# A change to a kernel

A Trainium2 kernel in raw Bass. Each change is traced through the code before it is run; then its result is given, and at the end why.

## The inputs

From the reference program:

~~~python
kernel_name = 'mk_decoder_preln_d1_seqx_r4_0616a1'
~~~

The reference program's inputs, by name, type and shape:

~~~text
x: float32 [32, 128, 512]
ctx_2048: float32 [32, 128, 512]
L0_attn_Wq: float32 [512, 512]
L0_attn_Wk: float32 [512, 512]
L0_attn_Wv: float32 [512, 512]
L0_attn_Wo: float32 [512, 512]
L0_attn_lq1: float32 [16]
L0_attn_lk1: float32 [16]
L0_attn_lq2: float32 [16]
L0_attn_lk2: float32 [16]
L0_xattn_Wq: float32 [128, 128]
L0_xattn_bq: float32 [128]
L0_xattn_Wk: float32 [128, 128]
L0_xattn_bk: float32 [128]
L0_xattn_Wv: float32 [128, 128]
L0_xattn_bv: float32 [128]
L0_xattn_Wo: float32 [128, 128]
L0_xattn_bo: float32 [128]
L0_ffn_gate_w: float32 [512, 32]
L0_ffn_w_gate: float32 [32, 512, 352]
L0_ffn_w_up: float32 [32, 512, 352]
L0_ffn_w_down: float32 [32, 352, 512]
L0_ffn_sw_gate: float32 [512, 704]
L0_ffn_sw_up: float32 [512, 704]
L0_ffn_sw_down: float32 [704, 512]
~~~

## The kernel

This version passes the check below. Parts that the changes do not touch are left out, as marked.

~~~python
# ... lines 1 to 3 stand in the diff
from concourse import mybir
from contextlib import ExitStack
NB = 32
BLK = 256
NBLK = 127
ROOM = 4096
NROW = 32 * ROOM
LAMBDA_INIT = 0.8 - 0.6 * math.exp(-0.3 * 12)
BIG = 3.0e38
C_ID, C_TRI, C_ONE, C_SEL, C_COS, C_SIN, C_MSK, C_AB, C_BI = 0, 128, 256, 384, 512, 1024, 1536, 1664, 1667
C_BA = C_BI + 1
# ... lines 15 to 22 stand in the diff
NX, NO, NC = 3, 4, 4
RE, X_SV, X_SG, X_TOK = 80, 0, 32, 64
NTOK = NB * 128
FAR = 1.0e6
f32, f32r, bf16, i32 = mybir.dt.float32, mybir.dt.float32r, mybir.dt.bfloat16, mybir.dt.int32
ALU, ACT, AX = mybir.AluOpType, mybir.ActivationFunctionType, mybir.AxisListType
def weave(rounds, *gens):
    count = [0] * len(gens)
    for k in range(1, rounds + 1):
        for i, (g, n) in enumerate(gens):
            while count[i] * rounds < k * (n or rounds):
                count[i] += 1
                next(g, None)
    for g, n in gens:
        if n is None:
            drain(g)
# ... lines 39 to 41 left out
def chain(*gens):
    for g in gens:
        yield from g
def rest(n):
    for _ in range(n):
        yield
def none(*_):
    return iter(())
def first_part(chain_a, prep, front, attend, tail, post_a, post_b, load_x=none, load_c=none, zero=none):
    for b in range(4):
        load_x(b)
    load_c(0)
# ... lines 54 to 72 stand in the diff
ITEMS = ([("s", n, s, s) for n in range(PRE) for s in range(2)] +
         [("m", b, i, b + 2) for b in range(NBLK) for i in range(2)] +
         [("s", n, s, NBLK + 2 + s) for n in range(PRE, NB) for s in range(2)])
# ... lines 76 to 78 left out
        self.last = {}
# ... lines 80 to 121 left out
def second_part(land, split, fetch, s1, s2, s3, s4, table, places):
# ... lines 123 to 145 left out
    for n in range(N + 1):
# ... lines 147 to 165 left out
        if n < N:
# ... lines 167 to 173 left out
            s2(n)
        for _ in range(3):
            next(spl, None)
        if n >= 1:
# ... lines 178 to 189 stand in the diff
    top = ExitStack()
    with top:
        def sb(stack, name, shape, dt=f32):
            return stack.enter_context(nc.sbuf_tensor(name, shape, dt))
        S = {n: top.enter_context(nc.semaphore("s_" + n)) for n in SIGNALS}
        XS = nc.dram_tensor("xs_sorted", (NROW, 512), f32, kind="Internal").ap()
        XE = nc.dram_tensor("xs_beside", (NROW, RE), f32, kind="Internal").ap()
        ps = top.enter_context(nc.psum_tensor("ps", [128, 8 * 512], f32))
        def bank(i, a=0, b=512):
            return ps[:, i * 512 + a:i * 512 + b]
        XN = nc.dram_tensor("x_normed", (NB, 128, 512), f32, kind="Internal").ap()
        AC = [nc.dram_tensor("sum_%d" % q, (NTOK + 128, 512), f32, kind="Internal").ap() for q in range(2)]
        CST = sb(top, "CST", [128, C_N])
# ... lines 203 to 209 left out
        ax = ExitStack()
        XB = sb(ax, "XB", [128, NXB, 512])
        WA = sb(ax, "WA", [128, 4, 4, 512])
        WX = sb(ax, "WX", [128, 4, 128])
        WV = sb(ax, "WV", [128, 256])
        WO = sb(ax, "WO", [128, 2, 128])
        BX = sb(ax, "BX", [128, 7])
        GW = sb(ax, "GW", [128, 4, 32])
# ... lines 218 to 228 stand in the diff
        neglam = sb(ax, "neglam", [128, 1])
        zrows = [XS[ROOM * x_:ROOM * x_ + BLK, :].rearrange("(p i) d -> p (i d)", i=2) for x_ in range(32)]
# ... lines 231 to 236 left out
        qA = sb(ax, "qA", [128, 4, 128])
        qB = sb(ax, "qB", [128, 4, 128])
        kT = sb(ax, "kT", [128, 4, 128])
        vA = sb(ax, "vA", [128, 512])
        nm = sb(ax, "nm", [128, 8])
        nb4 = sb(ax, "nb4", [128, 8])
        PA = sb(ax, "PA", [128, 8, 128])
        SU = sb(ax, "SU", [128, 32])
# ... lines 245 to 250 left out
        SQ = sb(ax, "SQ", [128, 16, 32])
        MS = sb(ax, "MS", [128, 16])
        MR = sb(ax, "MR", [128, 16])
        oT = sb(ax, "oT", [128, 4, 128])
# ... lines 255 to 257 left out
        T1 = sb(ax, "T1", [128, 2, 512])
        HI = sb(ax, "HI", [128, 2, 2, 512], f32r)
        LO = sb(ax, "LO", [128, 2, 2, 512], f32r)
        vh = sb(ax, "vh", [128, 2, 4, 8, 32])
        NM = sb(ax, "NM", [128, 4, 4])
        NT = sb(ax, "NT", [4, 512], f32r)
        ox = sb(ax, "ox", [128, 512])
        rc = sb(ax, "rc", [128, 16, 32])
# ... lines 266 to 268 left out
        x3 = sb(ax, "x3", [128, 2, 512])
# ... lines 270 to 309 left out
        YO = sb(mo, "YO", [128, NO, 512])
# ... lines 311 to 328 stand in the diff
                    m = pe.transpose(bank(b, 128 * c, 128 * c + 128), src(c), ident)
                return m
            def chain_a(b):
# ... lines 332 to 340 left out
                def proj(bk, w):
                    for ct in range(4):
                        for c in range(4):
                            m = pe.matmul(bank(bk, 128 * ct, 128 * ct + 128),
                                          WA[:, w, c, 128 * ct:128 * ct + 128], xT[:, c, :],
# ... lines 346 to 378 stand in the diff
                def turned(u):
                    pe.wait_ge(S["v_aw"], 4 * b + u + 1)
                    if u:
                        pe.wait_ge(S["v_o"], 4 * b + u)
# ... lines 383 to 414 left out
                pe.wait_ge(S["v_on"], b + 1)
                on = SQ[:, :, :].rearrange("p h d -> p (h d)")
                turn(lambda c: on[:, 128 * c:128 * c + 128], 0).then_inc(S["p_oT"], 1)
# ... lines 418 to 426 stand in the diff
                yield
                yield
                d = b % 2
                for kq in range(2):
                    src = cx[:, d, :] if kq == 0 else xm[:, :]
                    if kq == 0:
# ... lines 433 to 517 stand in the diff
                yield
                yield
# ... lines 520 to 526 stand in the diff
                m.then_inc(S["p_su"], 1)
# ... lines 528 to 541 stand in the diff
                yield
            def post_b(b):
                yield
# ... lines 545 to 555 stand in the diff
                yield
                yield
                yield
# ... lines 559 to 565 stand in the diff
                yield
# ... lines 567 to 579 stand in the diff
                return pe.matmul(out_, lh(1), rh(0), start=False, stop=last)
# ... lines 581 to 594 left out
            def s2(n):
# ... lines 596 to 649 left out
        def _(act):
            def chain_a(b):
# ... lines 652 to 657 left out
                act.activation(xT[:, :, :], bank(0), ACT.Copy).then_inc(S["a_xT"], 1)
                yield
                yield
                yield
# ... lines 662 to 671 stand in the diff
                    act.wait_ge(S["p_pv"], 4 * b)
                act.activation(vA[:, :], bank(0), ACT.Copy).then_inc(S["a_vA"], 1)
                def exps(u, part):
                    if part == 0:
                        act.wait_ge(S["v_nb"], 4 * b + u + 1)
# ... lines 677 to 683 stand in the diff
                def turned(u):
                    act.wait_ge(S["p_aw"], 4 * b + u + 1)
                    if 4 * b + u:
                        act.wait_ge(S["p_pv"], 4 * b + u)
# ... lines 688 to 720 left out
            def prep(b):
# ... lines 722 to 724 left out
                for kq in range(2):
                    yield
                    yield
# ... lines 728 to 779 stand in the diff
                yield
# ... lines 781 to 856 left out
        def _(dve):
# ... lines 858 to 866 left out
            def chain_a(b):
# ... lines 868 to 876 left out
                dve.wait_ge(S["a_qA"], b + 1)
# ... lines 878 to 889 stand in the diff
                    dve.tensor_scalar(nb4[:, :], nm[:, :], 0.25, None, ALU.mult).then_inc(S["v_nb"], 1)
                def weigh(u):
                    n = 4 * b + u
                    s1, s2 = SU[:, 8 * u:8 * u + 8:2], SU[:, 8 * u + 1:8 * u + 8:2]
# ... lines 894 to 936 left out
                dve.tensor_reduce(MS[:, :], SQ[:, :, :], AX.X, ALU.add).then_inc(S["v_ms"], 1)
# ... lines 938 to 941 left out
                dve.tensor_tensor(SQ[:, :, :], OA[:, :, :], MR[:, :].unsqueeze(2).broadcast_to([128, 16, 32]),
                                  ALU.mult).then_inc(S["v_on"], 1)
                yield
# ... lines 945 to 951 stand in the diff
                dve.wait_ge(S["v_x1"], b + 1)
                if b:
                    dve.wait_ge(S["p_r"], 4 * b)
                yield from normed(x, xm[:, :], 1, sX, b, "v_nx", "l_nx", "v_xm")
                for kq in range(2):
                    for pm in range(2):
                        w, tab, n = 2 * kq + pm, (C_COS, C_SIN)[pm], 4 * b + 2 * kq + pm + 1
# ... lines 959 to 965 stand in the diff
                    dve.wait_ge(S["v_t"], 4 * b + 2 * kq + 2)
                    dve.tensor_tensor(T1[:, 0, :], T1[:, 0, :], T1[:, 1, :], ALU.add).then_inc(S["v_tt"], 1)
                    yield
                    if kq == 0:
                        yield
# ... lines 971 to 1003 stand in the diff
                yield
                yield
                yield
                dve.wait_ge(S["p_su"], g + 1)
# ... lines 1008 to 1018 left out
                dve.tensor_tensor(on2[:, hh, :], bank(at["rc", g]), ox[:, :], ALU.mult).then_inc(S["v_on2"], 1)
# ... lines 1020 to 1025 left out
                dve.scalar_tensor_tensor(out=x, in0=bank(at["wx", b]), scalar=bo[:, 0:1], in1=x, op0=ALU.add,
                                         op1=ALU.add).then_inc(S["v_x2"], 1)
# ... lines 1028 to 1040 left out
                dve.tensor_copy(LM[:, 0:32], bank(bk, 0, 32)).then_inc(S["v_rt"], 1)
                dve.tensor_scalar(SG[:, :], bank(bk, 0, 32), -1.0, None, ALU.mult).then_inc(S["v_rt"], 1)
                groups = LM[:, 0:32].rearrange("p (g k) -> p g k", k=8)
                dve.wait_ge(S["v_rt"], r0 + 1)
                dve.tensor_reduce(G[:, 0:4], groups, AX.X, ALU.max).then_inc(S["v_rt"], 1)
# ... lines 1046 to 1050 left out
                dve.tensor_scalar(KP[:, :], G2[:, 0:4], -BIG, -1e30, ALU.not_equal, ALU.mult).then_inc(S["v_rt"], 1)
# ... lines 1052 to 1067 left out
                dve.tensor_scalar(SG[:, :], SG[:, :], 1.0, None, ALU.add).then_inc(S["v_rt"], 1)
# ... lines 1069 to 1076 left out
                dve.tensor_scalar(e3[:, d, X_SG:X_SG + 32], SG[:, :], SM[:, 0:1], None, ALU.mult).then_inc(S["v_rt"], 1)
                yield
                dve.wait_ge(S["p_rk"], b + 1)
                dve.tensor_tensor(SV[:, :], bank(at["rk", b], 0, 32), CST[:, C_BA:C_BA + 32],
                                  ALU.add).then_inc(S["v_rt"], 1)
                dve.wait_ge(S["v_rt"], r0 + 13)
                dve.tensor_tensor(e3[:, d, X_SV:X_SV + 32], SV[:, :], M[:, :], ALU.mult).then_inc(S["v_rt"], 1)
# ... lines 1084 to 1090 left out
                    yield
            dve.wait_ge(S["d_cst"], 16)
# ... lines 1093 to 1103 stand in the diff
            dve.wait_ge(S["a_le"], 1)
            dve.tensor_tensor(neglam[:, :], le[:, 1:2], le[:, 0:1], ALU.subtract).then_inc(S["v_lam"], 1)
            dve.wait_ge(S["v_lam"], 3)
            dve.tensor_scalar(neglam[:, :], neglam[:, :], -LAMBDA_INIT, None, ALU.add).then_inc(S["v_lam"], 1)
            dve.memset(G[:, :], BIG)
            dve.memset(LM[:, :], BIG)
            dve.memset(RM[:, :, :], 0.0).then_inc(S["v_pad"], 1)
            dve.wait_ge(S["p_bo"], 1)
            dve.tensor_tensor(bo[:, :], bank(7, 0, 1), BX[:, 6:7], ALU.add).then_inc(S["v_bo"], 1)
# ... lines 1113 to 1119 stand in the diff
                dve.wait_ge(S["d_xs%d" % q], 16 * NB // 2)
                dve.wait_ge(S["d_xn%d" % q], 16 * NB // 2)
# ... lines 1122 to 1267 left out
        def _(pool):
# ... lines 1269 to 1275 left out
            def chain_a(b):
                power(b, 0, sA, "v_na", "l_na")
                for k in range(28):
                    yield
                pool.wait_ge(S["v_ms"], b + 1)
                pool.tensor_scalar(MS[:, :], MS[:, :], 1.0 / 32, 1e-5, ALU.mult, ALU.add).then_inc(S["l_ms"], 1)
                pool.wait_ge(S["l_ms"], 3 * b + 1)
                pool.tensor_tensor(MR[:, :], MS[:, :], mh[:, :], ALU.pow).then_inc(S["l_ms"], 1)
                pool.wait_ge(S["l_ms"], 3 * b + 2)
                pool.tensor_scalar(MR[:, :], MR[:, :], 1.0 - LAMBDA_INIT, None, ALU.mult).then_inc(S["l_ms"], 1)
                yield from rest(7)
            def prep(b):
# ... lines 1288 to 1291 left out
                for kq in range(2):
# ... lines 1293 to 1295 left out
                    pool.wait_ge(S["a_hi"], 2 * b + kq + 1)
                    pool.tensor_tensor(LO[:, d, kq, :], T1[:, 0, :], HI[:, d, kq, :].bitcast(f32),
                                       ALU.subtract).then_inc(S["l_lo"], 1)
                    if kq == 0:
# ... lines 1300 to 1308 stand in the diff
                yield from rest(3)
            def post_b(b):
                d = b % 2
                power(b, 2, ST3[:, b, :], "v_n3", "l_n3")
# ... lines 1313 to 1347 left out
            def added(n):
# ... lines 1349 to 1354 left out
                if r == 1:
                    for e in range(PRE):
                        name, count = C.stored(e)
# ... lines 1358 to 1370 left out
            def s4(n):
                kind, a, i, k = ITEMS[n]
                if kind == "m":
                    added(n)
                    if C.row[n] == C.rows - 1:
                        for o in range(len(C.outs) - 2, len(C.outs)):
                            name, count = C.stored(o)
# ... lines 1378 to 1386 left out
        def _(sp):
            def load_x(b):
                if b >= NXB:
                    sp.wait_ge(S["v_x3"], b - NXB + 1)
                    sp.wait_ge(S["d_xs%d" % (b % 2)], 16 * ((b - NXB) // 2 + 1))
                sp.dma_start(XB[:, b % NXB, :], I["x"][b, :, :]).then_inc(S["d_x%d" % (b % NXB)], 16)
            def load_c(b):
                if b >= 2:
                    sp.wait_ge(S["p_vx"], 2 * (b - 1))
                    sp.wait_ge(S["p_r"], 4 * (b - 2) + 2)
                sp.dma_start(cx[:, b % 2, :], I["ctx"][b, :, :]).then_inc(S["d_c%d" % (b % 2)], 16)
            def zero():
                sp.wait_ge(S["l_z"], 1)
                for z in zrows:
                    sp.dma_start(z, zt[:, :]).then_inc(S["d_z"], 16)
# ... lines 1402 to 1404 left out
                for i in range(NB // 2):
                    sp.dma_start(AC[1][256 * i:256 * i + 256, :].rearrange("(p i) d -> p (i d)", i=2), zt[:, 0:1024]
                                 ).then_inc(S["d_z"], 16)
                for q in range(2):
                    sp.dma_start(AC[q][NTOK:NTOK + 128, :], zt[:, 0:512]).then_inc(S["d_z"], 16)
# ... lines 1410 to 1425 stand in the diff
                yield
                yield
                sp.wait_ge(S["v_x2"], b + 1)
# ... lines 1429 to 1438 left out
            for n, w in enumerate(("Wq", "Wk", "Wv", "Wo")):
                sp.dma_start(WA[:, n, :, :], I[w].rearrange("(c p) n -> p c n", p=128)).then_inc(S["d_w"], 16)
            sp.dma_start(WX[:, :, :], I["wx"]).then_inc(S["d_w"], 16)
            sp.dma_start(WV[:, :], I["wv"]).then_inc(S["d_w"], 16)
            sp.dma_start(WO[:, :, :], I["wo"]).then_inc(S["d_w"], 16)
# ... lines 1444 to 1453 stand in the diff
            def land(k):
                q, w = k % 2, SETS[k]
                if k >= 2:
                    sp.wait_ge(S["a_sp"], 6 * (k - 1))
                    sp.wait_ge(S["v_sp"], 6 * (k - 1))
                done = S["d_wt%d" % q]
# ... lines 1460 to 1512 left out
def constants():
    c = np.zeros((128, C_N), np.float32)
    p = np.arange(128)
    c[:, C_ID:C_ID + 128] = np.eye(128)
    c[:, C_TRI:C_TRI + 128] = p[:, None] < p[None, :]
    c[:, C_ONE:C_ONE + 128] = 1.0
    c[:, C_SEL:C_SEL + 128] = p[:, None] == (p[None, :] // 32) * 32 + 16
    inv = (np.float32(1.0) / np.float32(10000.0) ** (np.arange(0, 16, 2, dtype=np.float32) / np.float32(16))
           ).astype(np.float32)
    pos = (np.arange(512, dtype=np.float32)[:, None] * inv[None, :]).astype(np.float32)
    cos, sin = np.cos(pos).astype(np.float32), np.sin(pos).astype(np.float32)
    for r in range(128):
        d = r % 16
        c[r, C_COS:C_COS + 512] = cos[:, d % 8]
        c[r, C_SIN:C_SIN + 512] = -sin[:, d % 8] if d < 8 else sin[:, d % 8]
    c[:, C_MSK:C_MSK + 128] = np.where(p[None, :] > p[:, None], -1e30, 0.0)
    c[:, C_AB] = p % 32 < 16
    c[:, C_AB + 1] = p % 32 >= 16
    c[16, C_AB + 2] = 1.0
    c[:, C_BI] = p
# ... lines 1533 to 1545 stand in the diff
    Wk, Wq = g["L0_xattn_Wk"], g["L0_xattn_Wq"]
    wx = np.zeros((128, 4, 128), np.float32)
    bx = np.zeros((128, 7), np.float32)
    wv = np.zeros((128, 256), np.float32)
    wo = np.zeros((128, 2, 128), np.float32)
    turned = (np.arange(8)[:, None] * 16 + swap[None, :]).ravel()
    for kq, (W, b) in enumerate(((Wk, g["L0_xattn_bk"]), (Wq, g["L0_xattn_bq"]))):
        for pm, r in enumerate((np.arange(128), turned)):
            wx[:, 2 * kq + pm, :] = W[r, :].T
            bx[:, 2 * kq + pm] = b[r]
    for hh in range(2):
        for j in range(4):
            rows = 16 * (4 * hh + j) + np.arange(16)
            wv[:, 128 * hh + 32 * j:128 * hh + 32 * j + 16] = g["L0_xattn_Wv"][rows, :].T
            wo[32 * j:32 * j + 16, hh, :] = g["L0_xattn_Wo"][:, rows].T
# ... lines 1561 to 1567 stand in the diff
        "w_down": g["L0_ffn_w_down"], "sw_gate": g["L0_ffn_sw_gate"], "sw_up": g["L0_ffn_sw_up"],
        "sw_down": g["L0_ffn_sw_down"],
    }
    return {k: np.ascontiguousarray(v) for k, v in a.items()}
# ... lines 1572 to 1583 left out
~~~

## The check

Each version is built for the chip and then run in the instruction-level simulator with its race detector on. The run must end, and the outputs must be finite and agree with the reference within bounds. A version can fail by a data race, a semaphore race, a deadlock, NaN or inf, wrong values, a read of memory that it has not written, or a refusal by the build. The simulator fills memory that was never written with NaN and refuses most reads of bytes that still belong to an earlier tile.

## Change 1, to the kernel above

~~~diff
--- before.py
+++ after.py
@@ -1,3 +1,4 @@
+import itertools
 import math
 import numpy as np
 import concourse.bass as bass
@@ -15,8 +16,6 @@
 C_END = C_BA + 32
 C_N = C_END + 1
 NZ = 64 + NB // 2 + 2
-SPREAD = (0, 0, 1, 1, 0, 0, 1, 0, 1, 0)
-W_KHI, W_KLO, W_QHI, W_QLO = 6, 5, 2, 0
 NXB = 6
 AS = 17
 PRE = 4
@@ -54,19 +53,19 @@
     load_c(1)
     drain(chain_a(0))
     drain(prep(0))
-    weave(36, (chain_a(1), None), (front(0, 0), 18))
+    weave(36, (chain_a(1), None), (front(0, 0), 9))
     zero()
     for b in range(NB):
         ga = chain_a(b + 2) if b + 2 < NB else none()
         more = b + 1 < NB
         weave(20, (chain(tail(b - 1, 1), post_a(b - 1), prep(b + 1) if more else none()) if b else prep(1), None),
-              (chain(rest(4), attend(b, 0)), None), (front(b, 1), 20), (ga, AS))
+              (chain(rest(2), attend(b, 0)), 10), (front(b, 1), 10), (ga, AS))
         if b + 4 < NB:
             load_x(b + 4)
         if b + 2 < NB:
             load_c(b + 2)
         weave(20, (chain(tail(b, 0), post_b(b - 1) if b else none()), None),
-              (chain(rest(3), attend(b, 1)), None), (front(b + 1, 0) if more else none(), 20), (ga, AS))
+              (chain(rest(2), attend(b, 1)), 10), (front(b + 1, 0) if more else none(), 10), (ga, AS))
         drain(ga)
     drain(chain(tail(NB - 1, 1), post_a(NB - 1), post_b(NB - 1)))
 SETS = ["s0", "s1"] + list(range(NBLK)) + ["s0", "s1"]
@@ -178,12 +177,12 @@
             s4(n - 1)
         if n == mid - 1:
             drain(go_split(2))
-SIGNALS = """d_cst d_w d_rt0 d_rt1 d_z d_x0 d_x1 d_x2 d_x3 d_x4 d_x5 d_c0 d_c1 d_nt d_xs0 d_xs1 d_sc0 d_sc1
+SIGNALS = """d_cst d_w d_z d_x0 d_x1 d_x2 d_x3 d_x4 d_x5 d_c0 d_c1 d_nt d_k0 d_k1 d_k2 d_k3 d_q0 d_q1 d_q2 d_q3 d_xs0 d_xs1 d_sc0 d_sc1
 d_xn0 d_xn1 d_xi0 d_xi1 d_xi2 d_ei0 d_ei1 d_ei2 d_wt0 d_wt1 d_e0 d_e1 d_e2 d_e3 d_o0 d_o1 d_o2 d_o3 d_cb0 d_cb1 d_cb2 d_cb3 d_out0 d_out1 d_out2 d_out3
-p_bo p_xT p_q p_k p_v p_s p_aw p_pv p_oT p_wo p_r p_vx p_sp p_tp p_nt p_at p_av p_su p_rc p_wx p_x3 p_g p_rk
+p_bo p_xT p_q p_k p_v p_s p_aw p_pv p_oT p_wo p_r p_vx p_tp p_nt p_at p_av p_su p_rc p_wx p_x3 p_g p_rk
 p_cnt p_acr p_pl p_x p_gu p_h p_y
-a_le a_xT a_qA a_kT a_vA a_e a_awT a_sq a_oT a_hi a_vh a_qs a_px a_ox a_x3 a_sg a_xt a_si a_ht a_sp
-v_idb v_rep v_lam v_bo v_pad v_na v_nx v_n3 v_xn v_xm v_x3 v_qB v_nm v_nb v_cc v_aw v_o v_ms v_on v_x1 v_t v_tt v_ks
+a_le a_xT a_qA a_kT a_vA a_e a_awT a_sq a_oT a_hi a_vh a_px a_ox a_x3 a_sg a_xt a_si a_ht a_sp
+v_idb v_one v_lam v_bo v_pad v_na v_nx v_n3 v_xn v_xm v_x3 v_qB v_nm v_nb v_cc v_aw v_o v_ms v_on v_x1 v_t v_tt
 v_top v_nt v_r16 v_on2 v_x2 v_rt v_m v_si v_tab v_pl v_wr v_xt v_h v_ht v_y v_sp v_sum v_end
 l_mh l_z l_vh l_pad l_na l_nx l_n3 l_ms l_lo l_tk""".split()
 def build(nc, I, out):
@@ -218,11 +217,9 @@
         LQ = sb(ax, "LQ", [128, 4, 16])
         idb = sb(ax, "idb", [128, 128], bf16)
         mkb = sb(ax, "mkb", [128, 4, 128], bf16)
-        REP = sb(ax, "REP", [128, 8, 320], f32r)
-        KS = sb(ax, "KS", [128, 8, 512], f32r)
-        QS = sb(ax, "QS", [128, 8, 512], f32r)
-        PX = sb(ax, "PX", [128, 8, 512])
-        RT = PX[:, 0:2, :]
+        KS = sb(ax, "KS", [128, 2, 4, 512], f32r)
+        QS = sb(ax, "QS", [128, 2, 4, 512], f32r)
+        PX = sb(ax, "PX", [128, 4, 2, 512])
         lm = sb(ax, "lm", [128, 2, 16])
         ls = sb(ax, "ls", [128, 2])
         le = sb(ax, "le", [128, 2])
@@ -311,18 +308,24 @@
         CB = sb(mo, "CB", [128, NC, 2, 512])
         mo.close()
         C = Counts()
-        scores_ps = ps[:, 512:1536].rearrange("p (h k) -> p h k", k=128)
         at = {}
+        def two(key):
+            return ps[:, 512 * at[key]:512 * at[key] + 1024]
+        def scores_of(n):
+            return two(("s", n)).rearrange("p (h k) -> p h k", k=128)
         block = top.enter_context(nc.Block())
         @block.tensor
         def _(pe):
-            ring = {"n": 0, 3: None, 4: None}
-            def take(key, signal, count):
-                ring["n"] += 1
-                bk = at[key] = 3 + ring["n"] % 2
-                if ring[bk]:
-                    pe.wait_ge(*ring[bk])
-                ring[bk] = (S[signal], count)
+            ring = {1: [], 3: [], 5: []}
+            until = {1: 0, 3: 1, 5: 2}
+            taken = itertools.count(3)
+            def take(key, *last, hold=2):
+                bk = min(until, key=until.get)
+                for signal, count in ring[bk]:
+                    pe.wait_ge(S[signal], count)
+                ring[bk] = last
+                until[bk] = next(taken) + hold
+                at[key] = bk
                 return bk
             def turn(src, b):
                 for c in range(4):
@@ -346,33 +349,29 @@
                                           start=(c == 0), stop=(c == 3))
                     return m
                 pe.wait_ge(S["a_xT"], b + 1)
-                if b:
-                    pe.wait_ge(S["v_x1"], b)
-                proj(1, 0).then_inc(S["p_q"], 1)
-                yield
-                if b:
-                    pe.wait_ge(S["a_e"], 4 * b)
-                proj(2, 1).then_inc(S["p_k"], 1)
+                bk = take(("qk", b), ("v_qB", b + 1), ("a_kT", b + 1), hold=10)
+                proj(bk, 0).then_inc(S["p_q"], 1)
+                yield
+                proj(bk + 1, 1).then_inc(S["p_k"], 1)
                 yield
                 for c in range(4):
                     m = pe.matmul(bank(0), xT[:, c, :], WA[:, 2, c, :], start=(c == 0), stop=(c == 3))
                 m.then_inc(S["p_v"], 1)
                 yield
                 def scores(u):
-                    if u:
-                        pe.wait_ge(S["a_e"], 4 * b + u)
-                    else:
+                    if u == 0:
                         pe.wait_ge(S["v_qB"], b + 1)
                         pe.wait_ge(S["a_kT"], b + 1)
+                    bk = take(("s", 4 * b + u), ("a_e", 4 * b + u + 1), hold=12)
                     for r in range(2):
-                        pe.matmul(bank(1 + r), idb[:, :], mkb[:, :, :], start=True, stop=False,
+                        pe.matmul(bank(bk + r), idb[:, :], mkb[:, :, :], start=True, stop=False,
                                   skip_group_check=True)
                     for i in range(2):
                         for hf in range(2):
                             for r in range(2):
                                 q, j, ct = (qB if hf else qA), 2 * (u % 2) + r, 2 * (u // 2) + i
                                 col = i * 256 + hf * 128
-                                m = pe.matmul(bank(1 + r, col, col + 128), q[32 * j:32 * j + 32, ct, :],
+                                m = pe.matmul(bank(bk + r, col, col + 128), q[32 * j:32 * j + 32, ct, :],
                                               kT[32 * j:32 * j + 32, ct, :], start=False,
                                               stop=i == 1 and hf == 1, skip_group_check=True)
                     m.then_inc(S["p_s"], 1)
@@ -418,9 +417,9 @@
                 yield
                 yield
                 pe.wait_ge(S["a_oT"], b + 1)
-                pe.wait_ge(S["a_e"], 4 * b + 4)
+                bk = take(("wo", b), ("v_x1", b + 1), hold=6)
                 for c in range(4):
-                    m = pe.matmul(bank(1), oT[:, c, :], WA[:, 3, c, :], start=(c == 0), stop=(c == 3))
+                    m = pe.matmul(bank(bk), oT[:, c, :], WA[:, 3, c, :], start=(c == 0), stop=(c == 3))
                 m.then_inc(S["p_wo"], 1)
                 yield
             def prep(b):
@@ -433,85 +432,75 @@
                         pe.wait_ge(S["d_c%d" % d], 16 * (b // 2 + 1))
                     else:
                         pe.wait_ge(S["v_xm"], b + 1)
+                    bk = take(("r", 2 * b + kq), ("v_t", 4 * b + 2 * kq + 2), hold=4)
                     for pm in range(2):
-                        n = 4 * b + 2 * kq + pm + 1
-                        bk = take(("r", n), "v_t", n)
-                        pe.matmul(bank(bk), WX[:, 2 * kq + pm, :], src, start=True, stop=True).then_inc(S["p_r"], 1)
+                        pe.matmul(bank(bk + pm), WX[:, 2 * kq + pm, :], src, start=True, stop=True
+                                  ).then_inc(S["p_r"], 1)
                         yield
                     yield
                     if kq == 0:
-                        for s2 in range(2):
-                            n = 2 * b + s2 + 1
-                            bk = take(("vx", n), "a_vh", n)
-                            for i in range(2):
-                                sc = 2 * s2 + i
-                                m = pe.matmul(bank(bk, 256 * i, 256 * i + 256), src[:, 128 * sc:128 * sc + 128],
-                                              WV[:, :], start=True, stop=True)
-                            m.then_inc(S["p_vx"], 1)
-                            yield
+                        bk = take(("vx", b), ("a_vh", b + 1), hold=6)
+                        for sc in range(4):
+                            m = pe.matmul(bank(bk + sc // 2, 256 * (sc % 2), 256 * (sc % 2) + 256),
+                                          src[:, 128 * sc:128 * sc + 128], WV[:, :], start=True, stop=True)
+                            if sc == 3:
+                                m.then_inc(S["p_vx"], 1)
+                            if sc % 2:
+                                yield
             def front(b, hh):
                 d, g = b % 2, 2 * b + hh
-                def spread(j, kq):
-                    h = 4 * hh + j
-                    wh, wl = ((W_KHI, W_KLO), (W_QHI, W_QLO))[kq]
-                    pe.wait_ge(S["l_lo"], 2 * b + kq + 1)
-                    bk = take(("sp", g, j, kq), "a_qs" if kq else "v_ks", 4 * g + j + 1)
-                    pe.matmul(bank(bk), REP[:, h, 32 * wh:32 * wh + 128], HI[:, d, kq, :], start=True, stop=False)
-                    pe.matmul(bank(bk), REP[:, h, 32 * wl:32 * wl + 128], LO[:, d, kq, :],
-                              start=False, stop=True).then_inc(S["p_sp"], 1)
-                def top_of(j, qc):
-                    h, n = 4 * hh + j, 16 * g + 4 * j + qc + 1
-                    if qc == 0:
-                        pe.wait_ge(S["v_ks"], 4 * g + j + 1)
-                        pe.wait_ge(S["a_qs"], 4 * g + j + 1)
-                    bk = take(("tp", n), "v_top", n)
-                    pe.matmul(bank(bk), QS[:, h, 128 * qc:128 * qc + 128], KS[:, h, :],
-                              start=True, stop=True).then_inc(S["p_tp"], 1)
-                if g == 0:
-                    pe.wait_ge(S["v_rep"], 8)
-                spread(0, 0)
-                spread(0, 1)
-                yield
-                for j in range(4):
+                for p in range(2):
+                    pp = 2 * hh + p
                     for qc in range(4):
-                        top_of(j, qc)
-                        if j < 3 and qc >= 2:
-                            spread(j + 1, qc - 2)
-                        yield
-                pe.wait_ge(S["v_top"], 16 * g + 16)
-                bk = take(("nt", g), "v_nt", g + 1)
+                        n = 8 * g + 4 * p + qc
+                        if qc == 0:
+                            pe.wait_ge(S["d_k%d" % pp], 96 * (b + 1))
+                            pe.wait_ge(S["d_q%d" % pp], 96 * (b + 1))
+                        bk = take(("tp", n), ("v_top", n + 1))
+                        for i in range(2):
+                            m = pe.matmul(bank(bk + i), QS[64 * i:64 * i + 48, d, pp, 128 * qc:128 * qc + 128],
+                                          KS[64 * i:64 * i + 48, d, pp, :], start=True, stop=True)
+                        m.then_inc(S["p_tp"], 1)
+                        yield
+                pe.wait_ge(S["v_top"], 8 * g + 8)
+                bk = take(("nt", g), ("v_nt", g + 1))
                 for qc in range(4):
                     m = pe.transpose(ps[0:4, bk * 512 + 128 * qc:bk * 512 + 128 * qc + 128], NM[:, qc, :], ident)
                 m.then_inc(S["p_nt"], 1)
                 yield
             later = []
             def apply():
-                b, hh, sc, n = later.pop(0)
-                pe.wait_ge(S["a_px"], n + 4)
+                b, hh, sc = later.pop(0)
+                g = 2 * b + hh
+                pe.wait_ge(S["a_px"], 8 * g + 2 * sc + 2)
                 if sc == 0:
-                    pe.wait_ge(S["a_vh"], 2 * b + 2)
-                    if 2 * b + hh:
-                        pe.wait_ge(S["a_ox"], 2 * b + hh)
+                    pe.wait_ge(S["a_vh"], b + 1)
+                    if g:
+                        pe.wait_ge(S["a_ox"], g)
                     else:
                         pe.wait_ge(S["v_bo"], 1)
                 for j in range(4):
-                    pe.matmul(ps[32 * j:32 * j + 32, 7 * 512:8 * 512], vh[:, b % 2, sc, 4 * hh + j, :],
-                              PX[:, (n + j) % 8, :], start=(sc == 0), stop=(sc == 3),
-                              tile_position=(0, 32 * j)).then_inc(S["p_av"], 1)
+                    m = pe.matmul(ps[32 * j:32 * j + 32, 7 * 512:8 * 512], vh[:, b % 2, sc, 4 * hh + j, :],
+                                  PX[:, (8 * g + 2 * sc + j // 2) % 4, j % 2, :], start=(sc == 0), stop=(sc == 3),
+                                  tile_position=(0, 32 * j))
+                m.then_inc(S["p_av"], 1)
             def attend(b, hh):
+                d, g = b % 2, 2 * b + hh
                 for sc in range(4):
-                    for j in range(4):
-                        h, n = 4 * hh + j, 16 * (2 * b + hh) + 4 * sc + j
-                        if sc == 0 and j == 0:
-                            pe.wait_ge(S["d_nt"], 16 * (2 * b + hh + 1))
-                        if n >= 2:
-                            pe.wait_ge(S["a_px"], n - 1)
-                        pe.matmul(bank(5 + j % 2), KS[:, h, 128 * sc:128 * sc + 128], QS[:, h, :],
-                                  start=True, stop=True).then_inc(S["p_at"], 1)
-                        if sc and j == 1:
+                    for p in range(2):
+                        n, pp = 8 * g + 2 * sc + p, 2 * hh + p
+                        if sc == 0 and p == 0:
+                            pe.wait_ge(S["d_nt"], 32 * (g + 1))
+                        bk = take(("at", n), ("a_px", n + 1))
+                        for i in range(2):
+                            m = pe.matmul(bank(bk + i), KS[64 * i:64 * i + 49, d, pp, 128 * sc:128 * sc + 128],
+                                          QS[64 * i:64 * i + 49, d, pp, :], start=True, stop=True)
+                        m.then_inc(S["p_at"], 1)
+                        if sc and p == 1:
                             apply()
-                        yield
-                    later.append((b, hh, sc, n - 3))
+                        if p == 1:
+                            later.append((b, hh, sc))
+                        yield
             def tail(b, hh):
                 g = 2 * b + hh
                 apply()
@@ -520,7 +509,7 @@
                 yield
                 yield
                 pe.wait_ge(S["a_ox"], g + 1)
-                bk = take(("su", g), "v_r16", 2 * g + 1)
+                bk = take(("su", g), ("v_r16", 2 * g + 1))
                 for c in range(4):
                     m = pe.matmul(bank(bk, 4 * c, 4 * c + 4), ox[:, 128 * c:128 * c + 128],
                                   CST[:, C_SEL:C_SEL + 128:32], start=True, stop=True)
@@ -528,14 +517,14 @@
                 yield
                 yield
                 pe.wait_ge(S["v_r16"], 2 * g + 2)
-                bk = take(("rc", g), "v_on2", g + 1)
+                bk = take(("rc", g), ("v_on2", g + 1))
                 turn(lambda c: rc[:, 4 * c:4 * c + 4, :], bk).then_inc(S["p_rc"], 1)
                 yield
             def post_a(b):
                 yield
                 yield
                 pe.wait_ge(S["v_on2"], 2 * b + 2)
-                bk = take(("wx", b), "v_x2", b + 1)
+                bk = take(("wx", b), ("v_x2", b + 1))
                 for hh in range(2):
                     m = pe.matmul(bank(bk), WO[:, hh, :], on2[:, hh, :], start=(hh == 0), stop=(hh == 1))
                 m.then_inc(S["p_wx"], 1)
@@ -545,11 +534,11 @@
                 yield
                 yield
                 pe.wait_ge(S["v_x3"], b + 1)
-                bk = take(("x3", b), "a_x3", b + 1)
+                bk = take(("x3", b), ("a_x3", b + 1))
                 turn(lambda c: x3[:, b % 2, c:512:4], bk).then_inc(S["p_x3"], 1)
                 yield
                 pe.wait_ge(S["a_x3"], b + 1)
-                bk = take(("g", b), "v_rt", 15 * b + 2)
+                bk = take(("g", b), ("v_rt", 15 * b + 2))
                 for c in range(4):
                     m = pe.matmul(bank(bk, 0, 32), x3T[:, c, :], GW[:, c, :], start=(c == 0), stop=(c == 3))
                 m.then_inc(S["p_g"], 1)
@@ -559,7 +548,7 @@
                 pe.wait_ge(S["v_m"], b + 1)
                 if b == 0:
                     pe.wait_ge(S["v_pad"], 1)
-                bk = take(("rk", b), "v_rt", 15 * b + 13)
+                bk = take(("rk", b), ("v_rt", 15 * b + 13))
                 pe.matmul(bank(bk, 0, 32), CST[:, C_TRI:C_TRI + 128], M[:, :], start=True, stop=False)
                 pe.matmul(bank(bk, 0, 32), CST[:, C_ONE:C_ONE + 128], RM[:, b % 2, :],
                           start=False, stop=True).then_inc(S["p_rk"], 1)
@@ -567,13 +556,13 @@
                 for k in range(6):
                     yield
             pe.wait_ge(S["d_cst"], 16)
-            pe.wait_ge(S["d_w"], 160)
+            pe.wait_ge(S["d_w"], 192)
             for hh in range(2):
                 m = pe.matmul(bank(7, 0, 1), WO[:, hh, :], BX[:, 4 + hh:5 + hh], start=(hh == 0), stop=(hh == 1))
             m.then_inc(S["p_bo"], 1)
             first_part(chain_a, prep, front, attend, tail, post_a, post_b)
             pe.wait_ge(S["v_end"], 1)
-            pe.wait_ge(S["a_px"], 32 * NB)
+            pe.wait_ge(S["a_px"], 16 * NB)
             def three(out_, lh, rh, first, last):
                 pe.matmul(out_, lh(0), rh(0), start=first, stop=False)
                 pe.matmul(out_, lh(0), rh(1), start=False, stop=False)
@@ -662,10 +651,10 @@
                 act.wait_ge(S["p_q"], b + 1)
                 if b:
                     act.wait_ge(S["p_s"], 4 * b)
-                act.activation(qA[:, :, :], bank(1), ACT.Copy, scale=CST[:, C_AB:C_AB + 1]).then_inc(S["a_qA"], 1)
+                act.activation(qA[:, :, :], bank(at["qk", b]), ACT.Copy, scale=CST[:, C_AB:C_AB + 1]).then_inc(S["a_qA"], 1)
                 yield
                 act.wait_ge(S["p_k"], b + 1)
-                act.activation(kT[:, :, :], bank(2), ACT.Copy).then_inc(S["a_kT"], 1)
+                act.activation(kT[:, :, :], bank(at["qk", b] + 1), ACT.Copy).then_inc(S["a_kT"], 1)
                 yield
                 act.wait_ge(S["p_v"], b + 1)
                 if b:
@@ -677,7 +666,7 @@
                         if 4 * b + u:
                             act.wait_ge(S["v_aw"], 4 * b + u)
                     for h in range(4 * part, 4 * part + 4):
-                        e = act.activation(PA[:, h, :], scores_ps[:, h, :], ACT.Exp, bias=nb4[:, h:h + 1], scale=0.25,
+                        e = act.activation(PA[:, h, :], scores_of(4 * b + u)[:, h, :], ACT.Exp, bias=nb4[:, h:h + 1], scale=0.25,
                                            accum_out=SU[:, 8 * u + h:8 * u + h + 1])
                     if part:
                         e.then_inc(S["a_e"], 1)
@@ -728,52 +717,34 @@
                     yield
                     act.wait_ge(S["v_tt"], 2 * b + kq + 1)
                     if b >= 2:
-                        act.wait_ge(S["p_sp"], 16 * (b - 1))
+                        act.wait_ge(S["p_tp"], 16 * (b - 1))
                     act.activation(HI[:, d, kq, :], T1[:, 0, :], ACT.Copy).then_inc(S["a_hi"], 1)
                     if kq == 0:
-                        for s2 in range(2):
-                            n = 2 * b + s2 + 1
-                            act.wait_ge(S["p_vx"], n)
-                            if n == 1:
-                                act.wait_ge(S["l_vh"], 2)
-                            if b >= 2 and s2 == 0:
-                                act.wait_ge(S["p_av"], 32 * (b - 1))
-                            act.activation(
-                                vh[:, d, 2 * s2:2 * s2 + 2, :, 0:16].rearrange("p s h d -> p (s h) d"),
-                                bank(at["vx", n]).rearrange("p (s h) -> p s h", h=32)[:, :, 0:16],
-                                ACT.Copy).then_inc(S["a_vh"], 1)
-                            yield
+                        yield
+                        act.wait_ge(S["p_vx"], b + 1)
+                        if b == 0:
+                            act.wait_ge(S["l_vh"], 2)
+                        if b >= 2:
+                            act.wait_ge(S["p_av"], 8 * (b - 1))
+                        act.activation(vh[:, d, :, :, 0:16].rearrange("p s h d -> p (s h) d"),
+                                       two(("vx", b)).rearrange("p (s h) -> p s h", h=32)[:, :, 0:16],
+                                       ACT.Copy).then_inc(S["a_vh"], 1)
+                        yield
             def front(b, hh):
-                g = 2 * b + hh
-                def spread(j):
-                    act.wait_ge(S["p_sp"], 2 * (4 * g + j) + 2)
-                    if b and j == 0:
-                        act.wait_ge(S["p_at"], 16 * (g - 1))
-                    act.activation(QS[:, 4 * hh + j, :], bank(at["sp", g, j, 1]), ACT.Copy).then_inc(S["a_qs"], 1)
-                spread(0)
-                yield
-                for j in range(4):
-                    for qc in range(4):
-                        if j < 3 and qc == 3:
-                            spread(j + 1)
-                        yield
-                yield
+                yield from rest(9)
             def attend(b, hh):
-                for sc in range(4):
-                    for j in range(4):
-                        n = 16 * (2 * b + hh) + 4 * sc + j
-                        act.wait_ge(S["p_at"], n + 1)
-                        if n >= 8:
-                            act.wait_ge(S["p_av"], n - 7)
-                        elif n == 0:
-                            act.wait_ge(S["v_rep"], 8)
-                        act.activation(PX[:, n % 8, :], bank(5 + j % 2), ACT.Exp, scale=0.25).then_inc(S["a_px"], 1)
-                        yield
+                for k in range(8):
+                    n = 8 * (2 * b + hh) + k
+                    act.wait_ge(S["p_at"], n + 1)
+                    if n >= 4:
+                        act.wait_ge(S["p_av"], (n - 4) // 2 + 1)
+                    act.activation(PX[:, n % 4, :, :], two(("at", n)), ACT.Exp, scale=0.25).then_inc(S["a_px"], 1)
+                    yield
             def tail(b, hh):
                 g = 2 * b + hh
                 yield
                 yield
-                act.wait_ge(S["p_av"], 16 * g + 16)
+                act.wait_ge(S["p_av"], 4 * g + 4)
                 if g:
                     act.wait_ge(S["v_on2"], g)
                 act.activation(ox[:, :], bank(7), ACT.Copy).then_inc(S["a_ox"], 1)
@@ -878,12 +849,12 @@
                 yield
                 if b:
                     dve.wait_ge(S["p_s"], 4 * b)
-                dve.tensor_scalar(qB[:, :, :], bank(1), CST[:, C_AB + 1:C_AB + 2], None, ALU.mult).then_inc(S["v_qB"], 1)
+                dve.tensor_scalar(qB[:, :, :], bank(at["qk", b]), CST[:, C_AB + 1:C_AB + 2], None, ALU.mult).then_inc(S["v_qB"], 1)
                 yield
                 def tops(u):
                     n = 4 * b + u
                     dve.wait_ge(S["p_s"], n + 1)
-                    dve.tensor_reduce(nm[:, :], scores_ps, AX.X, ALU.max, negate=True).then_inc(S["v_nm"], 1)
+                    dve.tensor_reduce(nm[:, :], scores_of(n), AX.X, ALU.max, negate=True).then_inc(S["v_nm"], 1)
                     dve.wait_ge(S["v_nm"], n + 1)
                     if n:
                         dve.wait_ge(S["a_e"], n)
@@ -945,7 +916,7 @@
                 yield
                 yield
                 dve.wait_ge(S["p_wo"], b + 1)
-                dve.tensor_tensor(x, bank(1), x, ALU.add).then_inc(S["v_x1"], 1)
+                dve.tensor_tensor(x, bank(at["wo", b]), x, ALU.add).then_inc(S["v_x1"], 1)
                 yield
             def prep(b):
                 x = XB[:, b % NXB, :]
@@ -959,7 +930,7 @@
                         dve.wait_ge(S["p_r"], n)
                         if pm == 0 and 2 * b + kq:
                             dve.wait_ge(S["l_lo"], 2 * b + kq)
-                        dve.scalar_tensor_tensor(out=T1[:, pm, :], in0=bank(at["r", n]), scalar=BX[:, w:w + 1],
+                        dve.scalar_tensor_tensor(out=T1[:, pm, :], in0=bank(at["r", 2 * b + kq] + pm), scalar=BX[:, w:w + 1],
                                                  in1=CST[:, tab:tab + 512], op0=ALU.add,
                                                  op1=ALU.mult).then_inc(S["v_t"], 1)
                         yield
@@ -971,33 +942,22 @@
                         yield
             def front(b, hh):
                 g = 2 * b + hh
-                def spread(j):
-                    dve.wait_ge(S["p_sp"], 2 * (4 * g + j) + 1)
-                    if b and j == 0:
-                        dve.wait_ge(S["p_at"], 16 * (g - 1))
-                    dve.tensor_scalar(KS[:, 4 * hh + j, :], bank(at["sp", g, j, 0]), CST[:, C_AB + 2:C_AB + 3], None,
-                                      ALU.add).then_inc(S["v_ks"], 1)
-                spread(0)
-                yield
-                for j in range(4):
+                for p in range(2):
                     for qc in range(4):
-                        n = 16 * g + 4 * j + qc + 1
-                        dve.wait_ge(S["p_tp"], n)
-                        if g and j == 0 and qc == 0:
+                        n = 8 * g + 4 * p + qc
+                        dve.wait_ge(S["p_tp"], n + 1)
+                        if g and p == 0 and qc == 0:
                             dve.wait_ge(S["p_nt"], g)
-                        dve.tensor_reduce(NM[:, qc, j:j + 1], bank(at["tp", n]), AX.X, ALU.max,
-                                          negate=True).then_inc(S["v_top"], 1)
-                        if j < 3 and qc == 2:
-                            spread(j + 1)
-                        yield
-                bk = at["nt", g]
+                        dve.tensor_reduce(NM[:, qc, p:4:2], two(("tp", n)).rearrange("p (i k) -> p i k", k=512), AX.X,
+                                          ALU.max, negate=True).then_inc(S["v_top"], 1)
+                        yield
                 dve.wait_ge(S["p_nt"], g + 1)
                 if g:
-                    dve.wait_ge(S["d_nt"], 16 * g)
-                dve.tensor_copy(NT[:, :], ps[0:4, bk * 512:(bk + 1) * 512]).then_inc(S["v_nt"], 1)
+                    dve.wait_ge(S["d_nt"], 32 * g)
+                dve.tensor_copy(NT[:, :], ps[0:4, at["nt", g] * 512:at["nt", g] * 512 + 512]).then_inc(S["v_nt"], 1)
                 yield
             def attend(b, hh):
-                yield from rest(16)
+                yield from rest(8)
             def tail(b, hh):
                 g = 2 * b + hh
                 yield
@@ -1093,11 +1053,9 @@
             dve.tensor_copy(idb[:, :], ident).then_inc(S["v_idb"], 1)
             dve.tensor_copy(mkb[:, :, :], CST[:, C_MSK:C_MSK + 128].unsqueeze(1).broadcast_to([128, 4, 128])
                             ).then_inc(S["v_idb"], 1)
-            for h in range(8):
-                q = h % 2
-                dve.wait_ge(S["d_rt%d" % q], 16 * (h // 2 + 1))
-                dve.tensor_copy(REP[:, h, :], RT[:, q, 0:320]).then_inc(S["v_rep"], 1)
-            dve.wait_ge(S["d_w"], 160)
+            dve.tensor_copy(NT[:, :].rearrange("p (r k) -> p r k", k=128),
+                            CST[0:4, C_ONE:C_ONE + 128].unsqueeze(1).broadcast_to([4, 4, 128])).then_inc(S["v_one"], 1)
+            dve.wait_ge(S["d_w"], 192)
             dve.tensor_tensor(lm[:, :, :], LQ[:, 0:4:2, :], LQ[:, 1:4:2, :], ALU.mult).then_inc(S["v_lam"], 1)
             dve.wait_ge(S["v_lam"], 1)
             dve.tensor_reduce(ls[:, :], lm[:, :, :], AX.X, ALU.add).then_inc(S["v_lam"], 1)
@@ -1113,7 +1071,7 @@
             first_part(chain_a, prep, front, attend, tail, post_a, post_b)
             dve.wait_ge(S["v_rt"], 15 * NB)
             dve.wait_ge(S["p_rk"], NB)
-            dve.wait_ge(S["a_px"], 32 * NB)
+            dve.wait_ge(S["a_px"], 16 * NB)
             dve.wait_ge(S["l_n3"], 3 * NB)
             for q in range(2):
                 dve.wait_ge(S["d_sc%d" % q], 192 * NB // 2)
@@ -1300,9 +1258,9 @@
                         yield
                         yield
             def front(b, hh):
-                yield from rest(18)
+                yield from rest(9)
             def attend(b, hh):
-                yield from rest(16)
+                yield from rest(8)
             def tail(b, hh):
                 yield from rest(7)
             def post_a(b):
@@ -1410,16 +1368,32 @@
             def chain_a(b):
                 yield from rest(35)
             def prep(b):
-                yield from rest(10)
+                d = b % 2
+                def stack(kq):
+                    sp.wait_ge(S["l_lo"], 2 * b + kq + 1)
+                    if b >= 2:
+                        sp.wait_ge(S["p_at"], 16 * (b - 1))
+                    for h in range(8):
+                        done = S["d_%s%d" % ("kq"[kq], h // 2)]
+                        for r in range(3):
+                            part = LO if r == 1 + kq else HI
+                            sp.dma_start((QS if kq else KS)[64 * (h % 2) + 16 * r:64 * (h % 2) + 16 * r + 16, d, h // 2, :]
+                                         .bitcast(f32), part[16 * h:16 * h + 16, d, kq, :].bitcast(f32)
+                                         ).then_inc(done, 16)
+                yield from rest(7)
+                stack(0)
+                yield from rest(3)
+                stack(1)
             def front(b, hh):
                 g = 2 * b + hh
-                yield from rest(17)
+                yield from rest(8)
                 sp.wait_ge(S["v_nt"], g + 1)
-                sp.dma_start(QS[16:17, 4 * hh:4 * hh + 4, :].bitcast(f32), NT[:, :].bitcast(f32)
-                             ).then_inc(S["d_nt"], 16)
+                for i in range(2):
+                    sp.dma_start(QS[64 * i + 48:64 * i + 49, b % 2, 2 * hh:2 * hh + 2, :].bitcast(f32),
+                                 NT[2 * i:2 * i + 2, :].bitcast(f32)).then_inc(S["d_nt"], 16)
                 yield
             def attend(b, hh):
-                yield from rest(16)
+                yield from rest(8)
             def tail(b, hh):
                 yield from rest(7)
             def post_a(b):
@@ -1444,10 +1418,10 @@
             sp.dma_start(BX[:, :], I["bx"]).then_inc(S["d_w"], 16)
             sp.dma_start(GW[:, :, :], I["gate_w"].rearrange("(p c) n -> p c n", c=4)).then_inc(S["d_w"], 16)
             sp.dma_start(LQ[:, :, :], I["lq"].partition_broadcast(128)).then_inc(S["d_w"], 16)
-            for h in range(8):
-                if h >= 2:
-                    sp.wait_ge(S["v_rep"], h - 1)
-                sp.dma_start(RT[:, h % 2, 0:320], I["rep"][:, h, :]).then_inc(S["d_rt%d" % (h % 2)], 16)
+            sp.wait_ge(S["v_one"], 1)
+            for i in range(2):
+                sp.dma_start(KS[64 * i + 48:64 * i + 49, :, :, :].rearrange("p d q t -> p (d q) t").bitcast(f32),
+                             NT[i:i + 1, :].unsqueeze(1).broadcast_to([1, 8, 512]).bitcast(f32)).then_inc(S["d_w"], 16)
             first_part(chain_a, prep, front, attend, tail, post_a, post_b, load_x, load_c, zero)
             sp.wait_ge(S["v_end"], 1)
             sp.wait_ge(S["p_rk"], NB)
@@ -1533,13 +1507,6 @@
     c[:, C_BA:C_BA + 32] = np.arange(32)[None, :] * ROOM + 1
     c[:, C_END] = NTOK + p
     return c
-def spreading():
-    r = np.zeros((128, 8, 320), np.float32)
-    for h in range(8):
-        for n, on in enumerate(SPREAD):
-            for d in range(16 if on else 0):
-                r[16 * h + d, h, 32 * n + d] = 1.0
-    return r
 def laid_out(inputs):
     g = {k: np.asarray(v) for k, v in inputs.items()}
     swap = np.concatenate([np.arange(8, 16), np.arange(0, 8)])
@@ -1561,7 +1528,7 @@
             bx[32 * j:32 * j + 16, 4 + hh] = g["L0_xattn_bv"][rows]
     bx[:, 6] = g["L0_xattn_bo"]
     a = {
-        "x": g["x"], "ctx": g["ctx_2048"], "cst": constants(), "rep": spreading(), "wx": wx, "wv": wv, "wo": wo, "bx": bx,
+        "x": g["x"], "ctx": g["ctx_2048"], "cst": constants(), "wx": wx, "wv": wv, "wo": wo, "bx": bx,
         "Wq": g["L0_attn_Wq"], "Wk": g["L0_attn_Wk"], "Wv": g["L0_attn_Wv"], "Wo": g["L0_attn_Wo"],
         "lq": np.stack([g["L0_attn_lq1"], g["L0_attn_lk1"], g["L0_attn_lq2"], g["L0_attn_lk2"]]),
         "gate_w": g["L0_ffn_gate_w"], "w_gate": g["L0_ffn_w_gate"], "w_up": g["L0_ffn_w_up"],
~~~

### Trace

1. Hunks in order.
 - `SPREAD` and `W_*` go. `weave` gives `front` and `attend` 10 steps in 20 rounds (9 in the first weave).
 - Signals: `d_k0..3` and `d_q0..3` are new, `v_one` is new, and `p_sp`, `a_qs`, `v_ks`, `v_rep`, `d_rt*` go.
 - `REP` goes. `KS` and `QS` become [128,2,4,512], `PX` becomes [128,4,2,512].
 - PSUM: `take` now hands out bank pairs 1/2, 3/4, 5/6 with a `hold`. The Q/K projections, scores, output projection and attention scores all use it.
 - PE, ACT and DVE `front`/`attend` work on head pairs; `p_tp`, `p_at`, `a_px` count 8 per g, and `p_av` 4 per g.
 - SP: `stack` copies HI/LO into KS/QS with 48 DMAs per block. `d_nt` gets two DMAs per g. Ones rows arrive under `d_w`, which is now 192.

2. Space: 8·320·4 = 10240 bytes of REP go. KS, QS and PX keep 16384 bytes each. No growth.

3. Layout of the stacked operands. For K, `LO if r == 1 + kq` gives HI, LO, HI; for Q it gives HI, HI, LO. The contraction over 48 rows is KhiQhi + KloQhi + KhiQlo. Row 48 is 1 in KS and the negated maximum in QS. Head h sits at partition 64·(h%2), pair h//2, and PE uses `pp = 2*hh+p` with `i`, so h = 4hh+2p+i. In `NM[:, qc, p:4:2]` the column is p+2i, and the transposed row p+2i leaves through `NT[2*i:2*i+2]` to pairs 2hh and 2hh+1. Consistent.

4. Matmul operands start at partition 0 or 64 with 48 or 49 rows. The two row tiles write `bank(bk + i)`, which are different banks, so the rule in the Trainium skill's PSUM page about row tiles sharing a bank is kept. `two(...)` reads two adjacent banks in one DVE or ACT instruction, as the removed `scores_ps` did.

5. Ones rows. DVE fills NT and raises `v_one`; SP waits for it and sends 2 DMAs. Ten earlier DMAs (160) plus 32 is 192, matching both `d_w` waits. DVE next writes NT in `front(0,0)`, after its own wait for 192. The ones read of NT is closed. `stack` touches rows 0..47 and 64..111 only.

6. PX slots. Slot n%4 was last read by apply (n-4)//2, and ACT waits for `p_av` ≥ (n-4)//2+1. For n=4 that is 1, the apply with sc=0, which reads slots 0 and 1; n=5 also needs 1. `apply` waits for `a_px` ≥ 8g+2sc+2, which covers both pairs. For vh, `p_av` ≥ 8(b-1) covers block b-2. Closed.

7. Reuse of HI, KS and QS. ACT waits for `p_tp` ≥ 16(b-1) before rewriting HI[d]. Those tops follow PE's full `d_k`/`d_q` waits for block b-2, so the copies out of HI and LO have landed. SP waits for `p_at` ≥ 16(b-1) before refilling KS/QS[d]. Closed.

8. `d_nt`. Each g adds 32. DVE waits for 32g before rewriting NT and raising `v_nt`, so group g's DMAs start after group g-1's have landed. PE's wait for 32(g+1) comes at the start of `attend`, before the `p_nt` of group g+1. Closed.

9. Does the same hold for `d_k`? Each `d_k` semaphore gets 2 heads × 3 DMAs × 16 = 96 per block, and PE waits for `96 * (b + 1)` at `qc == 0` of each pair. The question is whether block b+1's DMAs can add to the semaphore before PE passes its wait for block b. The only gates in `stack(0)` are `l_lo` ≥ 2b+1 and, `if b >= 2`, `p_at`.

10. Middle trip, b ≥ 1. `front(b,1)` steps fall on rounds 1, 3, 5, ...; its pair 3 wait is step 4, round 9. `prep(b+1)` follows a 7-step `tail` and `post_a`, which starts with two yields; PE's first `p_r` matmul comes two more yields into `prep`, so after round 9. `l_lo` descends from that matmul through `v_t`, `v_tt` and `a_hi`, so the DMAs come after PE's wait. Closed for these trips.

11. First trip, b=0. The chain is `prep(1)` alone, so it starts in round 1. PE's calls: two yields, K's first r matmul in round 3, second in round 4. PE's `front(0,1)`: round 1 waits for `d_k2` and `d_q2` ≥ 96; the waits for `d_k3` and `d_q3` ≥ 96 come in round 9. So `p_r` reaches 6 before PE reaches the `d_k3` wait.

12. Following the rest for `prep(1)`, K. DVE's `v_t` and `v_tt` come from those two matmuls. DVE would be ordered by pair 3 only through its own `front(0,1)` step of round 9, which waits for `p_tp` ≥ 13. PE's prep has 10 yields and SP's 7+3. On DVE the printed yields are two `pm` steps, one after the add, two for `kq == 0`, and three for Q: 8, leaving about two for `normed` (its body is left out). The K add then falls near round 5, before round 9. ACT and Pool run `front` as `rest(9)`, so add no order. SP reaches `stack(0)` in call 8, and its `front(0,1)` wait for `v_nt` is in round 17.

13. Is another order available? For b=1 the `p_at` wait is skipped. Block 0's copies on `d_k3` are waited for only by PE in round 9; `front(0,0)` waits for pairs 0 and 1, and round 1 for pair 2. SP issued block 0's copies earlier, but the Trainium skill's DMA page states completion is not FIFO per issuing engine, and that a wait on a semaphore shared by DMAs in flight can be filled by the later one. So `d_k3` ≥ 96 may be met by a mix of block 0's and block 1's increments, unless PE's earlier waits already show that block 0's copies have landed: likely a wait with unordered increments. Finding.

14. `d_q3`: Q's second r matmul is in round 9 ahead of `front` in the weave, but DVE's Q add falls after its round 9 step, so DVE's `p_tp` ≥ 13 orders it. Not the same fault. Destination buffers of blocks 0 and 1 differ in d, so no write overlap; the harm would be an unproven KS read on PE.

15. `take` deadlock. r is taken with `hold=4` and its second half is issued a round later; three takes between could reach its pair with `v_t` unmet. Which pair is chosen depends on the `chain_a` yields, partly left out, so nothing is concluded.

16. Weighing: layout, counts and reuse close. The open place is the `d_k3` wait for block 0 against the copies of block 1, unordered by program structure whatever the timing. A race detector should report it as a semaphore race; the bank ring is a lesser, undecided risk of deadlock.

Verdict before the run: it fails with a semaphore race (chance of passing: 25 in 100).

### Result

The version deadlocked.

~~~text
DeadlockException: Deadlock detected!
simulate(): machine quiescent with 17 timeline(s) still parked — deadlock:
  core 0 I-1112: parked on SemWait { wait: SyncWait { sync_type: semaphore, id: 111, ant_name: Some("s_d_nt"), wait_mode: sem_ge_imm, wait_value: Some(160), wait_reg: None }, receive_overhead_ns: 12 }
  core 0 I-27536: parked on SemWait { wait: SyncWait { sync_type: semaphore, id: 164, ant_name: Some("s_p_at"), wait_mode: sem_ge_imm, wait_value: Some(33), wait_reg: None }, receive_overhead_ns: 4 }
  core 0 I-36377: parked on SemWait { wait: SyncWait { sync_type: semaphore, id: 162, ant_name: Some("s_p_tp"), wait_mode: sem_ge_imm, wait_value: Some(43), wait_reg: None }, receive_overhead_ns: 7 }
  core 0 I-48686: parked on SemWait { wait: SyncWait { sync_type: semaphore, id: 204, ant_name: Some("s_v_nx"), wait_mode: sem_ge_imm, wait_value: Some(8), wait_reg: None }, receive_overhead_ns: 35 }
[cut]
~~~

## Trying a fix

The shown lines are PE at `attend(2, 0)`, wanting `d_nt` 160 = 32·(4+1); ACT there, wanting `p_at` 33; DVE in `front(2, 1)`, wanting `p_tp` 43; and likely Pool on `v_nx`. DVE is past `v_nt` 5, so SP never issued group 4's copies. SP's line is cut. Before them SP runs `load_c(3)`, which waits for `p_vx` ≥ 2·(3-1) = 4. The change moved `m.then_inc(S["p_vx"], 1)` under `if sc == 3`, one count per block, so `prep(0)` to `prep(2)` give 3. The fourth needs `prep(3)`, which PE reaches only after the `d_nt` wait, and which reads the very context that `load_c(3)` loads. The repair must count one per block: reuse of `cx` needs block b-2, hence b-1. ACT's printed `p_vx` wait already does.

~~~diff
--- before.py
+++ after.py
@@ -1351,5 +1351,5 @@
             def load_c(b):
                 if b >= 2:
-                    sp.wait_ge(S["p_vx"], 2 * (b - 1))
+                    sp.wait_ge(S["p_vx"], b - 1)
                     sp.wait_ge(S["p_r"], 4 * (b - 2) + 2)
                 sp.dma_start(cx[:, b % 2, :], I["ctx"][b, :, :]).then_inc(S["d_c%d" % (b % 2)], 16)
~~~

Block b-2's last value matmul raises `p_vx` to b-1, so `load_c(3)` needs 2, already produced, and the old context is still protected together with the unchanged `p_r` wait. No space changes. Two risks remain: the possible semaphore race on `d_k3` between blocks 0 and 1 from steps 11 to 13, and a later bank choice in `take` that the deadlock may have hidden. The first weighs most, since nothing in this patch orders those copies. Chance of passing: 50 in 100.

The patched version passed the check.

The run confirms that this one wait stopped the kernel: with `b - 1` the check ends with right outputs (it was not run on a chip). The patch cures the fault and gives up nothing of the change, since SP still waits for block b-2's reads of `cx`. The race on `d_k3` that the forecast weighed most was not reported, nor did `take` stall in that run.

## Why change 1 failed

A count in a wait stands for the same point in the work only while the increments per trip stay the same. Before the change the two `s2` passes raised `p_vx` twice per block, so `2 * (b - 1)` meant b-1 finished blocks, the last of them block b-2, the previous reader of that `cx` slot. A chip would hang too: the Trainium skill's page on debugging hangs lists unsatisfiable semaphore waits as a cause.

The trace in hindsight. No step visited `load_c`. Step 1 lists new counts for `p_tp`, `p_at`, `a_px` and `p_av` but misses that `p_vx` halves, and so no wait on it was recounted. The untouched line `sp.wait_ge(S["p_vx"], 2 * (b - 1))` was printed; setting b=3 against three finished preps would have shown the stop.

Steps 9 to 13 called the `d_k3` wait a semaphore race. Step 13 left open whether PE's earlier waits already show that block 0's copies have landed, so the lack of an order was not established. The patched version keeps those lines and the race detector accepted it.

Step 16's "layout, counts and reuse close" is false, since the count of `p_vx` does not close, and its forecast of a race report did not come true. Step 10 also says pair 3 is waited for at step 4; counted from one it is step 5, and its round 9 is right, as in step 11. The ring deadlock of step 15 is not this one: the same `take` code runs to the end in the patched version.

To carry over. When a change alters how often a semaphore is incremented per loop trip, recount every wait on that semaphore, including waits on other engines in lines the diff leaves untouched.
